# Gated cross-attention followed by a top-two routed expert feed-forward layer

A Trainium2 kernel in raw Bass, and a series of changes to it. Each change is traced through the code, then its result is given.

The kernel normalises and projects its inputs in four groups of four blocks, runs sixteen blocks of eight-head attention, and then runs 40 routed tiles of expert feed-forward. The attention loop is pipelined: step `k` starts block `k` and finishes work on blocks `k - 1` to `k - 3`. The tensor engine does matmuls and transposes, the scalar engine exponentials and copies out of PSUM, the vector engine maxima, normalisation and routing arithmetic, and GpSimd inverse roots, value scaling and indirect transfers. PSUM is split into eight banks: `score_ps` takes four, `pt_ps` two, and `ps_a` (`bank[6]`) and `ps_b` one each. Order between engines comes from counted semaphores that the producing instruction raises and the consumer awaits with `wait_ge` at a count computed from the block or tile.

## The inputs

The reference program's inputs, by name, type and shape:

~~~text
x: float32 [16, 128, 128]
ctx_2048: float32 [16, 128, 256]
mask_BxS2_fk1: float32 [16, 128]
g_xattn: float32 [1]
g_ffn: float32 [1]
L0_xattn_W_src: float32 [256, 256]
L0_xattn_b_src: float32 [256]
L0_xattn_W_tgt: float32 [128, 128]
L0_xattn_b_tgt: float32 [128]
L0_xattn_W_out: float32 [128, 256]
L0_xattn_b_out: float32 [128]
L0_ffn_w1: float32 [8, 352, 128]
L0_ffn_w2: float32 [8, 128, 352]
L0_ffn_w3: float32 [8, 352, 128]
L0_ffn_new_w1: float32 [1, 352, 128]
L0_ffn_new_w2: float32 [1, 128, 352]
L0_ffn_new_w3: float32 [1, 352, 128]
L0_ffn_gate_weight: float32 [8, 128]
L0_ffn_new_gate_weight: float32 [1, 128]
L0_ffn_gate_bias: float32 [1]
~~~

## The kernel

This version passes the check below. Parts that the changes do not touch are left out, as marked.

~~~python
from contextlib import ExitStack
import concourse.bass as bass
from concourse import mybir
ALU = mybir.AluOpType
ACT = mybir.ActivationFunctionType
AX = mybir.AxisListType
F32 = mybir.dt.float32
BF16 = mybir.dt.bfloat16
I32 = mybir.dt.int32
F32R = mybir.dt.float32r
P = 128
NB = 16
D = 128
FC = 2
H, HD = 8, 16
HP = 32
UN = 4
NG = NB // UN
GT = UN * P
NE, HID = 9, 352
CH = [0, 128, 224]
NC = len(CH)
KH_POOL, KH_DVE = 1, 2
HH, RH = H // 2, P // 2
NT = 2 * NB + NE - 1
TR = 8
PARTS = [slice(0, 4), slice(4, 8), slice(8, 12), slice(12, 14), slice(14, 16)]
RW = D + 2
C_ID, C_WEIGHT = D, D + 1
CAP = NB * P + P
EARLY = (TR, TR)
TILES = EARLY + (NT - sum(EARLY),)
PACK, SHIFT = TR // 2, NE
NOWHERE = 1 << 20
SCALE = HD ** -0.5
MASKED = -1.0e30
LN_EPS = 1e-5
TOP_EPS = 1e-20
KNEE = 8.0
FLOOR = -88.72
STRETCH = 1024.0
CONSTS = {"ident": P, "head_rows": HH, "experts": NE, "rows_below": P, "first_rows": NE, "first_ids": 2 * UN, "nowhere": 1}
ROW_CONSTS = {"first_tiles": NE, "experts_upto": NE * NE, "tiles": NT, "digits": NT}
ROUNDER = 1.5 * 2.0 ** 23
NCTX, WARM = 3, 24
def build(nc, x, ctxT, mask, maskT, g2, consts, row_consts, w_srcT, b_src, w_tgtT, b_tgt, w_outT, b_out,
          w13T, w2T, gateT, gate_b, x_rows, y_rows, out):
    with ExitStack() as ctx:
        def sb(name, shape, dt=F32):
            return ctx.enter_context(nc.sbuf_tensor(name, shape, dt))
        def ps(name, shape):
            return ctx.enter_context(nc.psum_tensor(name, shape, F32))
        def sem(name):
            return ctx.enter_context(nc.semaphore(name))
# ... lines 55 to 85 left out
        GZ = UN * NE
# ... lines 87 to 106 left out
        ids_in = sb("ids_in", [P, TR], I32)
        xg, xg_high, xg_low, ids, zero = sb("xg", [P, TR, RW]), sb("xg_high", [P, 2, P], F32R), sb("xg_low", [P, 2, P], F32R), sb("ids", [P, TR], I32), sb("zero", [P, 1], I32)
        flat = [t[:].rearrange("p a h t -> p (a h t)") for t in (probs, probsT)]
        gated, hid = (flat[0][:, i * 2 * HID:(i + 1) * 2 * HID].rearrange("p (r h) -> p r h", r=2) for i in range(2))
# ... lines 111 to 115 left out
        with ExitStack() as projections:
            mask_b, ctx_r, xn1, xn1T, kT = (projections.enter_context(nc.sbuf_tensor(n, shape, F32)) for n, shape in (
# ... lines 118 to 121 left out
        ps_a, ps_b = ps("ps_a", [P, GT]), ps("ps_b", [P, GT])
        bank = [score_ps[:, i // 2, UN * (i % 2):UN * (i % 2) + UN, :] for i in range(4)]
        bank += [pt_ps[:, 0, :, :], pt_ps[:, 1, :, :]]
        bank = [b.rearrange("p a t -> p (a t)") for b in bank] + [ps_a[:, :], ps_b[:, :]]
        ld_src, ld_first, ld_bias, ld_out, ld_mask, ld_gate, ld_row = (sem(n) for n in (
            "ld_src", "ld_first", "ld_bias", "ld_out", "ld_mask", "ld_gate", "ld_row"))
# ... lines 128 to 148 left out
        pt_a, pt_b, pt_copied, pv, o_copied = sem("pt_a"), sem("pt_b"), sem("pt_copied"), sem("pv"), sem("o_copied")
        o_turned, rdened, normed, ul_turned, ul_copied = (sem(n) for n in ("o_turned", "rdened", "normed", "ul_turned", "ul_copied"))
        o_mm, x2_done, eps_added, var2, rstd2, ln2 = (sem(n) for n in (
            "o_mm", "x2_done", "eps_added", "var2", "rstd2", "ln2"))
        lg_mm, lg_kept, lg_ready, sig_exp, route_chain = (sem(n) for n in (
            "lg_mm", "lg_kept", "lg_ready", "sig_exp", "route_chain"))
        ids_cast, ids_copied, kept, w_high, w_low = sem("ids_cast"), sem("ids_copied"), sem("kept"), sem("w_high"), sem("w_low")
        pad_set, chosen, ranked, ranks_kept, weighed, label_set, rows_known, table_set = (sem(n) for n in (
            "pad_set", "chosen", "ranked", "ranks_kept", "weighed", "label_set", "rows_known", "table_set"))
        x_turned, x_high, x_low, h1_mm, h3_mm, silu_done, hid_done = (sem(n) for n in (
            "x_turned", "x_high", "x_low", "h1_mm", "h3_mm", "silu_done", "hid_done"))
        hid_turned, hid_copied, y_mm, y_done, y_added = (sem(n) for n in ("hid_turned", "hid_copied", "y_mm", "y_done", "y_added"))
        block = ctx.enter_context(nc.Block())
        def turns(step):
            for k in range(NB + 1):
                step(k, k % UN, k // UN)
        def routed(k, r, at):
            group, rest = divmod(k - at, UN)
            return group if r == at % UN and 0 <= group < NG else None
        def on(k, lag):
            return 0 <= k - lag < NB
        def after(b, n):
            return b >= n
        def tile_turns(eng, step, between):
            for k in range(sum(EARLY)):
                step(k, k % TR, k // TR)
                between(k)
            with eng.Fori(sum(EARLY) // TR, NT // TR) as i:
                for r in range(TR):
                    step(i * TR + r, r, i)
            for k in range(NT, NT + 3):
                step(k, k % TR, k // TR)
        def has(k, lag):
            return not isinstance(k, int) or 0 <= k - lag < NT
        @block.sync
        def _(sp):
            def load_x(n):
                sp.dma_start(xs[:, n * UN:(n + 1) * UN, :], x[n * UN:(n + 1) * UN].rearrange("b t d -> t b d")).then_inc(ld_x[n], 16)
            def load_ctx(j):
                cols = slice(j * GT, (j + 1) * GT)
                sp.dma_start(ctx_r[:, j % NCTX, :, :], ctxT[:, :, cols]).then_inc(ld_ctx[j], 16)
            def load_mask(j):
                cols = slice(j * GT, (j + 1) * GT)
                sp.dma_start(mask_b[:, cols], mask[cols].partition_broadcast(P)).then_inc(ld_msk[j], 16)
            def load_w13(n):
                sp.dma_start(w13_low[:, 3 * n:3 * n + 3].bitcast(F32), w13T[3 * n:3 * n + 3].rearrange("e p a b -> p e a b")).then_inc(ld_w13[n], 16)
            load_x(0)
            load_ctx(0)
            sp.dma_start(w_src[:], w_srcT).then_inc(ld_src, 16)
            sp.dma_start(cst[:], consts).then_inc(ld_first, 16)
            sp.dma_start(w_tgt[:], w_tgtT).then_inc(ld_first, 16)
# ... lines 200 to 250 left out
        def _(act):
# ... lines 252 to 259 left out
            def norm(j):
                act.wait_ge(rstd1, j + 1)
                if j >= 2:
                    act.wait_ge(xn1_turned, j - 1)
                for b in range(UN):
                    at = j * UN + b
                    last = nc.scalar.activation(xn1[:, j % 2, b, :], xs[:, at, :], ACT.Identity, scale=rs1[:, at:at + 1], bias=off1[:, at:at + 1])
                last.then_inc(ln1, 1)
            def high(e):
                act.wait_ge(ld_w13[e // 3], 16)
                nc.scalar.copy(w13_high[:, e], w13_low[:, e].bitcast(F32)).then_inc(w_high, 1)
            norm(0)
            def scale_out():
                act.wait_ge(ld_out, 2 * 16)
                nc.scalar.activation(tgates[:], gates[:], ACT.Tanh).then_inc(act_chain, 1)
                act.wait_ge(act_chain, 1)
                nc.scalar.activation(w_outg[:], w_out[:], ACT.Copy, scale=tgates[:, 0:1]).then_inc(scaled_w, 1)
            def scale_bias():
                act.wait_ge(ld_res, 16)
                nc.scalar.activation(b_resg[:], b_res[:], ACT.Copy, scale=tgates[:, 0:1]).then_inc(scaled_w, 1)
# ... lines 280 to 297 left out
            def exps(k, r, half):
                act.wait_ge(lessened, 2 * k + half + 1)
                if after(k, 2):
                    act.wait_ge(pt_b, k - 1)
                for h in range(half * UN, (half + 1) * UN):
                    last = nc.scalar.activation(probs[:, r % 2, h, :], score_ps[:, r % 2, h, :], ACT.Exp,
                                                bias=less[:, r % 2, h:h + 1])
                last.then_inc(prob, 1)
            def step(k, r, i):
                if on(k, 1):
                    b, q = k - 1, (r - 1) % 2
                    if after(b, 2):
                        act.wait_ge(pv, b - 1)
                    act.wait_ge(pt_a, b + 1)
                    nc.scalar.copy(probsT[:, q, 0:UN, :], pt_ps[:, 0, :, :]).then_inc(pt_copied, 1)
                    act.wait_ge(pt_b, b + 1)
                    nc.scalar.copy(probsT[:, q, UN:H, :], pt_ps[:, 1, :, :]).then_inc(pt_copied, 1)
                if on(k, 2) or on(k, 3):
                    turned_back(k)
                if on(k, 0):
                    exps(k, r, 0)
                if on(k, 1):
                    b = k - 1
                    act.wait_ge(pv, b + 1)
                    if after(b, 2):
                        act.wait_ge(o_turned, b - 1)
                    nc.scalar.copy(oT[:, (r - 1) % 2, :, :], ps_a[:, 0:2 * P].rearrange("p (a t) -> p a t", a=2)).then_inc(o_copied, 1)
                if on(k, 0):
                    exps(k, r, 1)
                if k < 2:
                    high(7 + k)
                if routed(k, r, 6) is not None:
                    sigmoid_exps(routed(k, r, 6))
            def sigmoid_exps(g):
                act.wait_ge(lg_ready, g + 1)
                if g >= 1:
                    act.wait_ge(weighed, g)
                nc.scalar.activation(sigs[:], logits[:], ACT.Exp, scale=-1.0).then_inc(sig_exp, 1)
            def turned_back(k):
                act.wait_ge(ul_turned, k - 1)
                if k >= 4:
                    act.wait_ge(o_mm, min(k - 3, NB))
                low, high = 0 if on(k, 2) else 1, 2 if on(k, 3) else 1
                nc.scalar.copy(ulT[:, k % 2, low:high, :], ps_b[:, low * P:high * P].rearrange("p (a t) -> p a t", a=high - low)).then_inc(ul_copied, 1)
            turns(step)
            nc.scalar.preload_act_table(ACT.Silu)
            def tile(k, r, i):
                if has(k, 0):
                    act.wait_ge(x_turned, k + 1)
                    if not isinstance(k, int) or k >= 2:
                        act.wait_ge(h3_mm, k - 1)
                    nc.scalar.copy(xg_high[:, r % 2, :], bank[6][:, 0:P]).then_inc(x_high, 1)
                if has(k, 1):
                    t, q = k - 1, (r - 1) % 2
                    act.wait_ge(h1_mm, t + 1)
                    if not isinstance(t, int) or t >= 2:
                        act.wait_ge(hid_done, t - 1)
                    nc.scalar.activation(gated[:, q, :], bank[q][:, 0:HID], ACT.Silu).then_inc(silu_done, 1)
                if has(k, 3):
                    t, place = k - 3, (r - 3) % TR
                    turn = i if r >= 3 else i - 1
                    act.wait_ge(y_mm, t + 1)
                    if not isinstance(k, int) or t >= TR:
                        act.wait_ge(st_y[place], turn * 16)
                    nc.scalar.activation(yt[:, place, :], bank[5][:, 0:D], ACT.Copy, scale=xg[:, place, C_WEIGHT:C_WEIGHT + 1]).then_inc(y_done, 1)
                if has(k, 2):
                    t, q = k - 2, r % 2
                    act.wait_ge(hid_turned, t + 1)
                    if not isinstance(t, int) or t >= 2:
                        act.wait_ge(y_mm, t - 1)
                    nc.scalar.copy(hidT[:, q, :, :], bank[4][:, 0:NC * P].rearrange("p (c t) -> p c t", c=NC)).then_inc(hid_copied, 1)
            def between(k):
                if k == 0:
                    turned_back(NB + 1)
                if k == 2:
                    turned_back(NB + 2)
                if k == 3:
                    sigmoid_exps(NG - 1)
                    nc.scalar.preload_act_table(ACT.Silu)
            tile_turns(act, tile, between)
        @block.gpsimd
        def _(pool):
# ... lines 380 to 389 left out
            def rstd(j):
                here = slice(j * UN, (j + 1) * UN)
                pool.wait_ge(var1, j + 1)
                nc.gpsimd.tensor_tensor(rs1[:, here], ve1[:, here], minus_half[:], ALU.pow).then_inc(scale1, 1)
                nc.gpsimd.tensor_tensor(less1[:, here], mv1[:, here, 0], minus_one[:], ALU.mult).then_inc(scale1, 1)
                pool.wait_ge(scale1, 2 * j + 2)
                nc.gpsimd.tensor_tensor(off1[:, here], less1[:, here], rs1[:, here], ALU.mult).then_inc(rstd1, 1)
# ... lines 397 to 412 left out
            def step(k, r, i):
                if on(k, 0):
                    if after(k, UN):
                        pool.wait_ge(pv, k - UN + 1)
                    nc.gpsimd.tensor_tensor(v_cur[:, r, :, 0:HD + 1], vals[:, k, :, :], factors[:, k:k + 1, :].to_broadcast([P, H, HD + 1]), ALU.mult).then_inc(v_set, 1)
                if on(k, 3):
                    rstd2_of(k - 3)
                for p in range(UN):
                    if routed(k, r, 2 * UN + 1 + min(p, 2)) is not None:
                        scatter(routed(k, r, 2 * UN + 1 + min(p, 2)), p)
                if on(k, 3):
                    keep(k - 3)
            def keep(b):
                par, place = b // UN % 2, b % UN
                pool.wait_ge(ln2, b + 1)
                nc.gpsimd.tensor_copy(stage[:, par, 1, place, 0:D], stage[:, par, 0, place, 0:D]).then_inc(kept, 1)
            def rstd2_of(b):
                q = b % 2
                pool.wait_ge(var2, b + 1)
                nc.gpsimd.tensor_scalar(ve2[:, q:q + 1], mv2[:, q, 1:2], LN_EPS, None, ALU.add).then_inc(eps_added, 1)
                pool.wait_ge(eps_added, b + 1)
                nc.gpsimd.tensor_tensor(rs2[:, q:q + 1], ve2[:, q:q + 1], minus_half[:, 0:1], ALU.pow).then_inc(rstd2, 1)
# ... lines 435 to 449 left out
            def tile(k, r):
                pool.wait_ge(ids_cast, k + 1)
                nc.gpsimd.tensor_tensor(ids[:, r:r + 1], ids_in[:, r:r + 1], zero[:], ALU.add).then_inc(ids_copied, 1)
                pool.wait_ge(ids_copied, k + 1)
                pool.wait_ge(y_done, k + 1)
                pool.indirect_dma_start(y_rows[:, :], bass.IndirectOffsetOnAxis(ap=ids[:, r:r + 1], axis=0), yt[:, r, :], None,
                                        bounds_check=last_row, oob_is_err=False).then_inc(st_y[r], 16)
# ... lines 457 to 470 left out
        def _(dve):
            links = [0]
            def link(ins):
                links[0] += 1
                ins.then_inc(dve_chain, 1)
                dve.wait_ge(dve_chain, links[0])
# ... lines 477 to 480 left out
            def stats(j):
# ... lines 482 to 488 left out
                here = slice(j * UN, (j + 1) * UN)
                nc.vector.tensor_scalar(ve1[:, here], mv1[:, here, 1], LN_EPS, None, ALU.add).then_inc(var1, 1)
            def mask_bias(j):
                cols = slice(j * GT, (j + 1) * GT)
                nc.vector.tensor_scalar(bias_b[:, cols], mask_b[:, cols], 0.0, MASKED, ALU.is_equal, ALU.mult).then_inc(bias_set, 1)
            def from_consts():
                dve.wait_ge(ld_mask, 16)
                dve.wait_ge(ld_first, 2 * 16)
                nc.vector.tensor_copy(factors[:, :, 0:HD], mask_t[:].unsqueeze(2).to_broadcast([P, NB, HD]))
                nc.vector.tensor_scalar(factors[:, :, HD:HD + 1], mask_t[:].unsqueeze(2), 0.0, None, ALU.not_equal).then_inc(bias_set, 1)
                nc.vector.tensor_copy(rows_below[:], part["rows_below"])
                nc.vector.tensor_copy(placed[:, 1, UN, :], part["first_rows"])
# ... lines 501 to 505 left out
            def low(e):
                dve.wait_ge(w_high, e + 1)
                nc.vector.tensor_tensor(w13_low[:, e], w13_low[:, e].bitcast(F32), w13_high[:, e].bitcast(F32), ALU.subtract).then_inc(w_low, 1)
            def spread(j):
                dve.wait_ge(k_done, j + 2)
                for h in range(KH_POOL, KH_DVE):
                    last = nc.vector.tensor_scalar(kheads[:, h, j * GT:(j + 1) * GT], kT[:, j % 2, :], head_rows[:, h:h + 1], None, ALU.mult)
                last.then_inc(kh_dve, 1)
            for j in range(NG):
# ... lines 515 to 523 left out
                dve.wait_ge(kh_act, j + 1)
                nc.vector.scalar_tensor_tensor(kT[:, r, :], bank[1], b_key[:, 0:1], mask_b[:, cols], ALU.add, ALU.mult).then_inc(k_done, 1)
                dve.wait_ge(q_mm, j + 1)
                nc.vector.scalar_tensor_tensor(qT[:, cols], bank[2], b_qry[:, 0:1], mask_b[:, cols], ALU.add, ALU.mult).then_inc(q_done, 1)
                mask_bias(j)
                if j == 0:
# ... lines 530 to 534 left out
                dve.wait_ge(r_mm, j + 3)
                nc.vector.tensor_tensor(xs[:, here, :], bank[3].rearrange("p (b d) -> p b d", b=UN), xs[:, here, :], ALU.add).then_inc(r_done, 1)
                if j + 1 < NG:
                    spread(j)
# ... lines 539 to 541 left out
            LINKS = {"clamp": 1, "keys": 4, "choose": 3, "weigh": 4, "place": 2}
            def route_link(g, stage_name, ins):
                route_links[stage_name] = route_links.get(stage_name, 0) + 1
                before = sum(n for name, n in LINKS.items() if list(LINKS).index(name) < list(LINKS).index(stage_name))
                ins.then_inc(route_chain, 1)
                dve.wait_ge(route_chain, g * sum(LINKS.values()) + before + route_links[stage_name])
            def clamp(g):
                route_links.clear()
                dve.wait_ge(lg_kept, g + 1)
                nc.vector.tensor_scalar(logits[:, 0:GZ], z[:], FLOOR, None, ALU.max).then_inc(lg_ready, 1)
                route_link(g, "clamp", nc.vector.tensor_scalar(key[:].rearrange("p b e -> p (b e)"), z[:], FLOOR, KNEE, ALU.max, ALU.min))
                assert route_links["clamp"] == LINKS["clamp"]
# ... lines 554 to 578 left out
            def of_choices(v):
                return v.unsqueeze(1).to_broadcast([P, 2, GZ])
            flat_choices, flat_of, flat_slots = (t[:].rearrange("p c b e -> p c (b e)") for t in (choices, chosen_of, slots_of))
            def weigh(g):
# ... lines 583 to 591 left out
                nc.vector.scalar_tensor_tensor(stage[:, g % 2, :, :, C_WEIGHT], sel_sig[:], tgates[:, 1:2], total[:].unsqueeze(1).to_broadcast([P, 2, UN]),
                                               ALU.mult, ALU.mult).then_inc(weighed, 1)
                nc.vector.tensor_scalar(stage[:, g % 2, :, :, C_ID], part["first_ids"].rearrange("p (c b) -> p c b", c=2), 2.0 * UN * g, None, ALU.add)
                assert route_links["weigh"] == LINKS["weigh"]
            def place_rows(g):
                route_links.clear()
                dve.wait_ge(ranks_kept, g + 1)
                ranked_row = placed[:, g % 2, 0:UN, :].rearrange("p b e -> p (b e)")
                route_link(g, "place", nc.vector.tensor_tensor(flat_slots, flat_choices, of_choices(ranked_row), ALU.mult))
                route_link(g, "place", nc.vector.tensor_reduce(slot_f[:], slots_of[:], AX.X, ALU.add))
                assert route_links["place"] == LINKS["place"]
            def label_rows(g):
                nc.vector.tensor_copy(slot[:, g % 2], slot_f[:]).then_inc(label_set, 1)
            def maxima(k, r, half):
                here = slice(half * UN, (half + 1) * UN)
                dve.wait_ge(scores, 2 * k + half + 1)
                nc.vector.tensor_reduce(less[:, r % 2, here], score_ps[:, r % 2, here, :], AX.X, ALU.max, negate=True).then_inc(lessened, 1)
            def unturn(b, q):
                dve.wait_ge(o_turned, b + 1)
                turned = ps_b[:, 0:2 * P].rearrange("p (h c) -> p h c", h=H)
                nc.vector.reciprocal(rden[:, q, :], turned[:, :, HD]).then_inc(rdened, 1)
                dve.wait_ge(rdened, b + 1)
                if b >= 2:
                    dve.wait_ge(ul_turned, b - 1)
                nc.vector.tensor_tensor(upd[:, q, :].rearrange("p (h d) -> p h d", h=H), turned[:, :, 0:HD],
                                        rden[:, q, :].unsqueeze(2).to_broadcast([P, H, HD]), ALU.mult).then_inc(normed, 1)
            def norm2(b):
                q, par, place = b % 2, b // UN % 2, b % UN
                dve.wait_ge(rstd2, b + 1)
                if b >= 2 * UN:
                    dve.wait_ge(st_rows[place], (b // UN - 1) * 32)
                nc.vector.scalar_tensor_tensor(stage[:, par, 0, place, 0:D], xs[:, b, :], mv2[:, q, 0:1], rs2[:, q:q + 1].to_broadcast([P, D]),
                                               ALU.subtract, ALU.mult).then_inc(ln2, 1)
            def logits_of(g):
                dve.wait_ge(lg_mm, g * UN + UN)
                nc.vector.tensor_tensor(z[:].rearrange("p (b e) -> p b e", b=UN), ps_b[:, 3 * P:3 * P + GZ].rearrange("p (b e) -> p b e", b=UN),
                                        gate_bb[:].unsqueeze(1).to_broadcast([P, UN, NE]), ALU.add).then_inc(lg_kept, 1)
            def keep_ranks(g):
                dve.wait_ge(ranked, g + 1)
                nc.vector.tensor_tensor(placed[:, g % 2], ps_b[:, 3 * P + GZ:3 * P + 2 * GZ + NE].rearrange("p (b e) -> p b e", e=NE),
                                        placed[:, (g + 1) % 2, UN:UN + 1, :].to_broadcast([P, UN + 1, NE]), ALU.add).then_inc(ranks_kept, 1)
            def second(b):
                q = b % 2
                if b == 0:
                    dve.wait_ge(res_done, NG)
                dve.wait_ge(o_mm, b + 1)
                nc.vector.tensor_tensor(xs[:, b, :], ps_b[:, 2 * P:3 * P], xs[:, b, :], ALU.add).then_inc(x2_done, 1)
                dve.wait_ge(x2_done, b * 2 + 1)
                nc.vector.bn_stats(st2[:, q, :], xs[:, b, :]).then_inc(x2_done, 1)
                dve.wait_ge(x2_done, b * 2 + 2)
                if b >= 2:
                    dve.wait_ge(ln2, b - 1)
                nc.vector.bn_aggr(mv2[:, q, :], st2[:, q, :]).then_inc(var2, 1)
            def step(k, r, i):
                if on(k, 0):
                    maxima(k, r, 0)
                if on(k, 2):
                    unturn(k - 2, r % 2)
                if on(k, 3):
                    norm2(k - 3)
                if on(k, 0):
                    maxima(k, r, 1)
                if 2 + k < NE:
                    low(2 + k)
                if routed(k, r, UN + 3) is not None:
                    make_keys(routed(k, r, UN + 3))
                if routed(k, r, 2 * UN) is not None:
                    weigh(routed(k, r, 2 * UN))
                if k == 3 * UN + 1:
                    table_counts(0)
                if k == 3 * UN + 2:
                    table_rows(0)
                if on(k, 2):
                    dve.wait_ge(o_mm, k - 1)
                    if routed(k, r, UN + 2) is not None:
                        logits_of(routed(k, r, UN + 2))
                    if routed(k, r, 2 * UN) is not None:
                        keep_ranks(routed(k, r, 2 * UN))
                    second(k - 2)
                if routed(k, r, UN + 3) is not None:
                    choose(routed(k, r, UN + 3))
                if routed(k, r, 2 * UN) is not None:
                    place_rows(routed(k, r, 2 * UN))
                    label_rows(routed(k, r, 2 * UN))
                if routed(k, r, UN + 2) is not None:
                    clamp(routed(k, r, UN + 2))
            table_links = [0]
            def table_link(ins):
                table_links[0] += 1
                ins.then_inc(table_chain, 1)
                dve.wait_ge(table_chain, table_links[0])
            def table_span(n):
                return TILES[n], slice(0, TILES[n]), [1, TILES[n], NE]
            def table_counts(n):
                tiles, first, by_expert = table_span(n)
# ... lines 687 to 705 left out
                table_link(nc.vector.tensor_reduce(row_f[:, first], jumped[:, first], AX.X, ALU.add))
                nc.vector.scalar_tensor_tensor(digits[:, first], expert_f[:, first], NE - 1.0, part["digits"][0:1, first], ALU.min, ALU.mult)
                table_link(nc.vector.scalar_tensor_tensor(row_f[:, first], row_f[:, first], used[:, 0:1], part["tiles"][0:1, first], ALU.add, ALU.add))
                nc.vector.tensor_scalar(row_of[:, at:at + tiles], row_f[:, first], float(NE * CAP // P), float(P), ALU.min, ALU.mult).then_inc(rows_known, 1)
                table_link(nc.vector.tensor_reduce(packed_f[:, packs], digits[:, first].rearrange("p (n d) -> p n d", d=PACK), AX.X, ALU.add))
                nc.vector.tensor_copy(experts_packed[:, packs], packed_f[:, packs]).then_inc(table_set, 1)
            def table_used(n):
                tiles, first, by_expert = table_span(n)
                table_link(nc.vector.tensor_scalar(reach[:, 1:NE + 1], end[:], float(tiles), None, ALU.min))
                if n:
                    table_link(nc.vector.tensor_tensor(step_of[:], reach[:, 1:NE + 1], reach[:, 0:NE], ALU.subtract))
                    table_link(nc.vector.tensor_tensor(used[:, 0:NE], used[:, 0:NE], step_of[:], ALU.add))
                else:
                    table_link(nc.vector.tensor_tensor(used[:, 0:NE], reach[:, 1:NE + 1], reach[:, 0:NE], ALU.subtract))
            turns(step)
            unturn(NB - 1, 1)
            def tile(k, r, i):
                if has(k, 0):
                    dve.wait_ge(x_high, k + 1)
                    if not isinstance(k, int) or k >= 2:
                        dve.wait_ge(h3_mm, k - 1)
                    nc.vector.tensor_tensor(xg_low[:, r % 2, :], bank[6][:, 0:P], xg_high[:, r % 2, :].bitcast(F32), ALU.subtract).then_inc(x_low, 1)
                if has(k, 1):
                    t, q = k - 1, (r - 1) % 2
                    dve.wait_ge(silu_done, t + 1)
                    dve.wait_ge(h3_mm, t + 1)
                    if not isinstance(t, int) or t >= 2:
                        dve.wait_ge(hid_turned, t - 1)
                    nc.vector.tensor_tensor(hid[:, q, :], gated[:, q, :], bank[2 + q][:, 0:HID], ALU.mult).then_inc(hid_done, 1)
                if has(k, 3):
                    t, place = k - 3, (r - 3) % TR
                    turn = i if r >= 3 else i - 1
                    dve.wait_ge(ld_tile[place], turn * 16 + 16)
                    if not isinstance(k, int) or t >= TR:
                        dve.wait_ge(st_y[place], turn * 16)
                    nc.vector.tensor_copy(ids_in[:, place:place + 1], xg[:, place, C_ID:C_ID + 1]).then_inc(ids_cast, 1)
            def between(k):
# ... lines 743 to 775 left out
        def _(pe):
            pe.wait_ge(ones_set, 1)
            for n in range(WARM):
                nc.tensor.matmul(bank[5], ones[:], ones[:].unsqueeze(1).to_broadcast([P, UN, P]), start=True, stop=True)
            pe.wait_ge(ld_src, 16)
            for j in range(NG):
# ... lines 782 to 784 left out
                for b in range(UN):
                    for f in range(FC):
                        last = nc.tensor.matmul(bank[0][:, b * P:(b + 1) * P], ctx_r[:, here, f, b * P:(b + 1) * P], w_src[:, f, D:2 * D],
                                                start=(f == 0), stop=(f == FC - 1))
                last.then_inc(v_mm, 1)
# ... lines 790 to 797 left out
                for f in range(FC):
                    last = nc.tensor.matmul(bank[1], w_src[:, f, 0:D], ctx_r[:, here, f, :], start=(f == 0), stop=(f == FC - 1))
                last.then_inc(k_mm, 1)
                pe.wait_ge(xn1_copied, j + 2)
                pe.wait_ge(q_done, j + 1)
                nc.tensor.matmul(bank[2], w_tgt[:], xn1T[:, r, :], start=True, stop=True).then_inc(q_mm, 1)
                pe.wait_ge(scaled_w, 1)
                pe.wait_ge(r_done, j + 1)
                for b in range(UN):
                    last = nc.tensor.matmul(bank[3][:, b * P:(b + 1) * P], xn1T[:, r, b * P:(b + 1) * P], w_outg[:, 0, :], start=True, stop=True)
                last.then_inc(r_mm, 1)
            def score_products(k, r, pair, half):
                rows, heads = slice(half * RH, (half + 1) * RH), slice(2 * pair, 2 * pair + 2)
                nc.tensor.matmul(score_ps[:, r % 2, half * HH + 2 * pair:half * HH + 2 * pair + 2, :], qT[rows, k * P:(k + 1) * P],
                                 kheads[rows, heads, k * P:(k + 1) * P], start=(pair == 0), stop=False, tile_position=(half * RH, 0),
                                 skip_group_check=True)
            def score_bias(k, r, half):
                rows = slice(half * RH, (half + 1) * RH)
                nc.tensor.matmul(score_ps[:, r % 2, half * HH:(half + 1) * HH, :], share[rows, :],
                                 bias_b[rows, k * P:(k + 1) * P].unsqueeze(1).to_broadcast([RH, HH, P]),
                                 start=False, stop=True, tile_position=(half * RH, 0), skip_group_check=True).then_inc(scores, 1)
            def step(k, r, i):
                if k == 0:
                    pe.wait_ge(q_done, NG + 1)
                if k == 1:
                    pe.wait_ge(r_done, NG + 1)
                if isinstance(k, int) and k == UN:
                    pe.wait_ge(kh_pool, NG + 2)
                    pe.wait_ge(kh_dve, NG)
                    pe.wait_ge(kh_act, NG + 2)
                    pe.wait_ge(bias_set, 1 + NG)
                if on(k, 0):
                    if after(k, 2):
                        pe.wait_ge(prob, 2 * k - 2)
                    for pair in range(2):
                        for half in range(2):
                            score_products(k, r, pair, half)
                    for half in range(2):
                        score_bias(k, r, half)
                if on(k, 2):
                    turn_out(k - 2)
                if on(k, 1):
                    b, q = k - 1, (r - 1) % 2
                    for half, done in enumerate((pt_a, pt_b)):
                        pe.wait_ge(prob, 2 * b + half + 1)
                        if after(b, 1):
                            pe.wait_ge(pt_copied, b * 2 - 1 + half)
                        for h in range(UN):
                            last = nc.tensor.transpose(pt_ps[:, half, h, :], probs[:, q, half * UN + h, :], ident)
                        last.then_inc(done, 1)
                if on(k, 2) or on(k, 3):
                    turn_rows(k)
                if on(k, 1):
                    b, q, place = k - 1, (r - 1) % 2, (r - 1) % UN
                    pe.wait_ge(v_set, b + 1)
                    if after(b, 1):
                        pe.wait_ge(o_copied, b)
                    for h in range(H):
                        pe.wait_ge(pt_copied, b * 2 + 1 + h // UN) if h % UN == 0 else None
                        row = HP * (h % UN)
                        last = nc.tensor.matmul(ps_a[row:row + HP, (h // UN) * P:(h // UN + 1) * P], v_cur[:, place, h, :], probsT[:, q, h, :],
                                                start=True, stop=True, tile_position=(0, row))
                    last.then_inc(pv, 1)
                if on(k, 2) or on(k, 3):
                    gate_and_out(k)
            def rank(g):
                pe.wait_ge(chosen, g + 1)
                sel, at = both[:].rearrange("p b e -> p (b e)"), 3 * P + GZ
                nc.tensor.matmul(ps_b[:, at:at + GZ], rows_below[:], sel, start=True, stop=False, skip_group_check=True)
                for n in range(1, UN):
                    nc.tensor.matmul(ps_b[:, at + n * NE:at + GZ], ones[:], sel[:, 0:(UN - n) * NE], start=False, stop=(n == UN - 1), skip_group_check=True)
                for b in range(UN):
                    last = nc.tensor.matmul(ps_b[:, at + GZ:at + GZ + NE], ones[:], both[:, b, :], start=(b == 0), stop=(b == UN - 1), skip_group_check=True)
                last.then_inc(ranked, 1)
            def keep_busy(free_bank, times):
                for n in range(times):
                    nc.tensor.matmul(bank[free_bank], ones[:], ones[:].unsqueeze(1).to_broadcast([P, UN, P]), start=True, stop=True)
            def turn_out(b):
                if b == NB - 2:
                    keep_busy(2 * (b % 2), 3)
                pe.wait_ge(o_copied, b + 1)
                if b >= 1:
                    pe.wait_ge(x2_done, (b - 1) * 2 + 1)
                for a in range(2):
                    last = nc.tensor.transpose(ps_b[:, a * P:(a + 1) * P], oT[:, b % 2, a, :], ident)
                last.then_inc(o_turned, 1)
            def turn_rows(k):
                if on(k, 2):
                    if k >= 3 * UN and k % UN == 0:
                        keep_busy(2 * ((k - 1) % 2), 8 if k < NB else 5)
                    pe.wait_ge(normed, k - 1)
                    if routed(k, k % UN, 2 * UN) is not None:
                        rank(routed(k, k % UN, 2 * UN))
                    last = nc.tensor.transpose(ps_b[:, 0:P], upd[:, k % 2, :], ident)
                if on(k, 3):
                    b = k - 3
                    pe.wait_ge(ln2, b + 1)
                    if not on(k, 2):
                        pe.wait_ge(x2_done, NB * 2 - 1)
                    last = nc.tensor.transpose(ps_b[:, P:2 * P], stage[:, b // UN % 2, 0, b % UN, 0:D], ident)
                last.then_inc(ul_turned, 1)
            def gate_and_out(k):
                pe.wait_ge(ul_copied, k - 1)
                if on(k, 3):
                    at = 3 * P + (k - 3) % UN * NE
                    nc.tensor.matmul(ps_b[:, at:at + NE], ulT[:, k % 2, 1, :], gate_w[:], start=True, stop=True).then_inc(lg_mm, 1)
                if on(k, 2):
                    nc.tensor.matmul(ps_b[:, 2 * P:3 * P], ulT[:, k % 2, 0, :], w_outg[:, 1, :], start=True, stop=True).then_inc(o_mm, 1)
            pe.wait_ge(v_done, NG + 1)
            pe.wait_ge(k_done, NG + 1)
            pe.wait_ge(kh_pool, 2 + 2)
            pe.wait_ge(kh_dve, 2)
            pe.wait_ge(kh_act, 2 + 2)
            pe.wait_ge(bias_set, 1 + 2)
            pe.wait_ge(ld_gate, 2 * 16)
            turns(step)
            turn_out(NB - 1)
# ... lines 915 to 918 left out
            def unpack_next(i, n):
                pe.reg_load(late if n % 2 else early, experts_packed[0:1, bass.ds(i * 2 + n, 1)])
            def expert(at):
                if at not in unpacked:
                    pack = pe.snap(early if 0 <= at < PACK else late, min_val=0, max_val=SHIFT ** PACK - 1)
                    unpacked[at] = pe.snap(pack // SHIFT ** (at % PACK) % SHIFT)
                return unpacked[at]
            def hidden(dst, q, e, a):
                def of(w):
                    return w[:, bass.ds(e, 1), a, :].rearrange("p o h -> p (o h)")
                nc.tensor.matmul(dst[:, 0:HID], xg_low[:, q, :], of(w13_high), start=True, stop=False)
                nc.tensor.matmul(dst[:, 0:HID], xg_high[:, q, :], of(w13_low), start=False, stop=False)
                return nc.tensor.matmul(dst[:, 0:HID], xg_high[:, q, :], of(w13_high), start=False, stop=True)
            unpack_next(0, 0)
            def tile(k, r, i):
                if r == 0:
                    unpacked.clear()
                if has(k, 0):
                    if r % PACK == PACK - 1:
                        if isinstance(k, int) and r == TR - 1:
                            pe.wait_ge(table_set, i + 2)
                        unpack_next(i, r // PACK + 1)
                    pe.wait_ge(ld_tile[r], i * 16 + 16)
                    if not isinstance(k, int) or k >= 1:
                        pe.wait_ge(x_low, k)
                    nc.tensor.transpose(bank[6][:, 0:P], xg[:, r, 0:D], ident).then_inc(x_turned, 1)
                if has(k, 1):
                    t, q = k - 1, (r - 1) % 2
                    e = expert(r - 1)
                    pe.wait_ge(x_low, t + 1)
                    if not isinstance(t, int) or t >= 2:
                        pe.wait_ge(hid_done, t - 1)
                    hidden(bank[q], q, e, 0).then_inc(h1_mm, 1)
                    hidden(bank[2 + q], q, e, 1).then_inc(h3_mm, 1)
                if has(k, 3):
                    t3, q3 = k - 3, (r - 3) % 2
                    e3 = expert(r - 3)
                    pe.wait_ge(hid_copied, t3 + 1)
                    if not isinstance(t3, int) or t3 >= 1:
                        pe.wait_ge(y_done, t3)
                    for c in range(NC):
                        last = nc.tensor.matmul(bank[5][:, 0:D], hidT[:, q3, c, :], w2[:, bass.ds(e3, 1), c, :].rearrange("p o d -> p (o d)"),
                                                start=(c == 0), stop=(c == NC - 1))
                    last.then_inc(y_mm, 1)
                if has(k, 2):
                    t2, q2 = k - 2, r % 2
                    pe.wait_ge(hid_done, t2 + 1)
                    if not isinstance(t2, int) or t2 >= 1:
                        pe.wait_ge(hid_copied, t2)
                    for c, c0 in enumerate(CH):
                        last = nc.tensor.transpose(bank[4][:, c * P:(c + 1) * P], hid[:, q2, c0:c0 + P], ident)
                    last.then_inc(hid_turned, 1)
# ... lines 971 to 985 left out
def kernel(x, ctx_2048, mask_BxS2_fk1, g_xattn, g_ffn, L0_xattn_W_src, L0_xattn_b_src, L0_xattn_W_tgt, L0_xattn_b_tgt,
# ... lines 987 to 991 left out
    def split(a):
        return a.reshape(-1, P, a.shape[1]).transpose(1, 0, 2)
# ... lines 994 to 999 left out
    parts = {
# ... lines 1001 to 1009 left out
        "digits": np.tile(float(SHIFT) ** np.arange(PACK), NT // PACK),
# ... lines 1011 to 1035 left out
    args = [nc.dram_tensor(k, v.shape, mybir.dt.from_np(v.dtype), kind="ExternalInput").ap() for k, v in arrays.items()]
    out = nc.dram_tensor("out_0", (NB, P, D), F32, kind="ExternalOutput").ap()
    x_rows = nc.dram_tensor("x_rows", (NE * CAP + P, RW), F32).ap()
    y_rows = nc.dram_tensor("y_rows", (2 * NB * P, D), F32).ap()
# ... lines 1040 to 1043 left out
~~~

## The check

Each version is built for the chip and then run in the instruction-level simulator with its race detector on. The run must end, and the outputs must be finite and agree with the reference within bounds. A version can fail by a data race (a PSUM bank conflict among them), a semaphore race, a deadlock, NaN or inf, wrong values, a read of memory that it has not written, or a refusal by the build. The simulator fills memory that was never written with NaN and refuses most reads of bytes that still belong to an earlier tile.

## Change 1, to the kernel above

~~~diff
--- before.py
+++ after.py
@@ -167,6 +167,8 @@
             return group if r == at % UN and 0 <= group < NG else None
         def on(k, lag):
             return 0 <= k - lag < NB
+        def behind_choice(k):
+            return routed(k, k % UN, 2 * UN) is not None
         def after(b, n):
             return b >= n
         def tile_turns(eng, step, between):
@@ -178,6 +180,8 @@
                     step(i * TR + r, r, i)
             for k in range(NT, NT + 3):
                 step(k, k % TR, k // TR)
+        def rounds_on_dve(k):
+            return isinstance(k, int) and k == 4
         def has(k, lag):
             return not isinstance(k, int) or 0 <= k - lag < NT
         @block.sync
@@ -342,7 +346,7 @@
             turns(step)
             nc.scalar.preload_act_table(ACT.Silu)
             def tile(k, r, i):
-                if has(k, 0):
+                if has(k, 0) and not rounds_on_dve(k):
                     act.wait_ge(x_turned, k + 1)
                     if not isinstance(k, int) or k >= 2:
                         act.wait_ge(h3_mm, k - 1)
@@ -721,6 +725,10 @@
             unturn(NB - 1, 1)
             def tile(k, r, i):
                 if has(k, 0):
+                    if rounds_on_dve(k):
+                        dve.wait_ge(x_turned, k + 1)
+                        dve.wait_ge(h3_mm, k - 1)
+                        nc.vector.tensor_copy(xg_high[:, r % 2, :], bank[6][:, 0:P]).then_inc(x_high, 1)
                     dve.wait_ge(x_high, k + 1)
                     if not isinstance(k, int) or k >= 2:
                         dve.wait_ge(h3_mm, k - 1)
~~~

The change has the vector engine instead of the scalar engine write `xg_high` for the tile with `k == 4`, and adds the helpers `rounds_on_dve` and `behind_choice`, the latter uncalled. Two things are to be checked: whether `x_high` rises once per tile and in tile order with two engines incrementing it, and whether the vector engine's waits on `x_turned` and `h3_mm` cover its read of `bank[6]` and its write of `xg_high`.

`tile_turns` hands `tile` the plain integers 0 to 15 before its `Fori`, so `rounds_on_dve(k)` holds once, at `k == 4`. There the scalar engine skips its block and the vector engine's copy carries `.then_inc(x_high, 1)`. That copy is issued after tile 3's `dve.wait_ge(x_high, k + 1)`, a wait for 4. The scalar engine's next increment needs `x_turned` at 6. The transpose that raises it waits for `x_low` at 5, which the vector engine raises only behind its own wait for `x_high` at 5. The counts 4, 5 and 6 arrive in tile order, one per tile.

The copy reads `bank[6]` once `x_turned` is 5. The transpose of tile 4 had waited for `x_low` at 4, behind the scalar engine's read for tile 3. The next write of `bank[6]` needs `x_low` at 5, after both vector reads.

Slot 0 of `xg_high` was last read by `hidden` for tile 2, and `h3_mm` at 3 marks that tile's last group. Tile 3 already waited for the same 3, so that wait adds no stall.

Verdict: it passes the check.

Result: the version passed the check.

## Change 2, to the kernel above

~~~diff
--- before.py
+++ after.py
@@ -888,12 +888,14 @@
                     pe.wait_ge(normed, k - 1)
                     if routed(k, k % UN, 2 * UN) is not None:
                         rank(routed(k, k % UN, 2 * UN))
+                if on(k, 3):
+                    pe.wait_ge(ln2, k - 2)
+                    if not on(k, 2):
+                        pe.wait_ge(x2_done, NB * 2 - 1)
+                if on(k, 2):
                     last = nc.tensor.transpose(ps_b[:, 0:P], upd[:, k % 2, :], ident)
                 if on(k, 3):
                     b = k - 3
-                    pe.wait_ge(ln2, b + 1)
-                    if not on(k, 2):
-                        pe.wait_ge(x2_done, NB * 2 - 1)
                     last = nc.tensor.transpose(ps_b[:, P:2 * P], stage[:, b // UN % 2, 0, b % UN, 0:D], ident)
                 last.then_inc(ul_turned, 1)
             def gate_and_out(k):
~~~

In `turn_rows`, the change moves the waits on `ln2` and `x2_done` ahead of the transpose of `upd` into `ps_b`. Two things are to be checked: whether `ln2` can reach `k - 2` without anything that depends on that transpose or its `ul_turned` increment, and whether every access to `ps_b` by another engine is still ordered against both transposes.

Count `k - 2` of `ln2` comes from `norm2(k - 3)`, which, up to `k == 16`, the vector engine's step `k` calls ahead of `second(k - 2)`. Its `rstd2` count needs `var2` at `k - 2`, raised by `second(k - 3)` one step earlier. In the kernel above this wait already stands before `last.then_inc(ul_turned, 1)`, so `ln2` is reached without that increment. Only the transpose of `upd` is newly held, and where `on(k, 3)` is true it carries no increment of its own.

`ps_b` is 512 fp32 columns, one bank. `pe.wait_ge(normed, k - 1)` still precedes both transposes and covers the reads in `unturn(k - 2)`. `turn_out(k - 2)` has waited for `x2_done` at `(b - 1) * 2 + 1`, past the vector reads of step `k - 1`. `gate_and_out(k - 1)` has waited for `ul_copied` at `k - 2`, past the scalar read.

The next scalar read waits for `ul_turned`, raised by the last transpose. The Trainium skill's page "PSUM — Partial Sum Buffer" states that matmuls complete in program order, so the first transpose is finished too.

Verdict: it passes the check.

Result: the version passed the check.

## Change 3, on top of change 1

~~~diff
--- before.py
+++ after.py
@@ -167,8 +167,6 @@
             return group if r == at % UN and 0 <= group < NG else None
         def on(k, lag):
             return 0 <= k - lag < NB
-        def behind_choice(k):
-            return routed(k, k % UN, 2 * UN) is not None
         def after(b, n):
             return b >= n
         def tile_turns(eng, step, between):
@@ -866,6 +864,8 @@
                         last = nc.tensor.matmul(ps_a[row:row + HP, (h // UN) * P:(h // UN + 1) * P], v_cur[:, place, h, :], probsT[:, q, h, :],
                                                 start=True, stop=True, tile_position=(0, row))
                     last.then_inc(pv, 1)
+                if on(k, 2) and routed(k, r, 2 * UN) is not None:
+                    rank(routed(k, r, 2 * UN))
                 if on(k, 2) or on(k, 3):
                     gate_and_out(k)
             def rank(g):
~~~

The change adds a call of `rank` in the tensor engine's `step` before `gate_and_out`, keeps the call in `turn_rows`, and deletes the uncalled `behind_choice`. Two things are to be checked: whether the count of `ranked` still matches the `g + 1` that `keep_ranks` awaits, and whether the added matmuls into `ps_b` are ordered against the scalar engine's read of `ps_b` in `turned_back`.

`rank` ends with `last.then_inc(ranked, 1)`, and `routed(k, k % UN, 2 * UN)` names a group at `k` of 8, 12 and 16. Both calls now run there, so `ranked` is 2 after step 8, and `keep_ranks(1)` finds its 2 before group 1 is ranked. Before that call, step 12 of the vector engine runs `dve.wait_ge(o_mm, k - 1)`, and the tensor engine raises that count in `gate_and_out`, behind both calls. The surplus alone does not let that read go early.

At `k == 8`, `turn_rows` raises `ul_turned` to 7. `turned_back(8)` waits for that 7 and for `o_mm` at 5, then copies `ps_b` columns 0 to 255. Meanwhile the tensor engine runs the `pv` matmuls, which wait for `o_copied` at 7 and `pt_copied` at 15 and 16. The scalar engine raises all of these ahead of `turned_back(8)`.

The added `rank(0)` waits only for `chosen` at 1, already met by the first call, and writes from column 420. `pe.wait_ge(ul_copied, k - 1)` comes later, in `gate_and_out`. Read and write can therefore meet in one bank on the same partitions.

Verdict: it fails with a data race.

Result: the version failed with a data race.

~~~text
PsumBankConflict: PSUM bank conflict (core 0): Activation READ(ps_b) and the earlier PE WRITE(ps_b) both use PSUM bank 7, partitions 0-31, and nothing orders them: the earlier instruction is PE instruction #336 and engine Activation is only synchronized with PE instructions through #320. Two engines may not access one 2048-byte PSUM bank within the same 32-partition quadrant at the same time, reads included and whether or not their bytes overlap (here partitions 0-127 on PE and 0-127 on Activation): the bank is one single-ported RAM per partition and the hardware does not arbitrate. On trn2 the NEFF runs to completion and NRT reports TRAINIUM_NC_ERROR_TYPE_PSUM_COLLISION (NRT_EXEC_COMPLETED_WITH_ERR, code 1004), a colliding read can return corrupted data and a colliding Activation or DVE write is mostly dropped; measured for every pairing of a PE write, an Activation read or write and a DVE read or write in one block, clean across quadrants and across banks. Order the two with a semaphore wait, or put them on different banks. (neuron-cc's scheduler fences such pairs, in a pass concourse does not run; Tile serializes the accesses to each PSUM bank.)
[cut]
~~~

## Change 4, on top of change 1

~~~diff
--- before.py
+++ after.py
@@ -346,7 +346,7 @@
             turns(step)
             nc.scalar.preload_act_table(ACT.Silu)
             def tile(k, r, i):
-                if has(k, 0) and not rounds_on_dve(k):
+                if has(k, 0):
                     act.wait_ge(x_turned, k + 1)
                     if not isinstance(k, int) or k >= 2:
                         act.wait_ge(h3_mm, k - 1)
~~~

The change removes the `rounds_on_dve` exclusion from the scalar engine's `tile`, while the vector engine's copy into `xg_high` for that tile stays. Two things are to be checked: whether `x_high` still counts one increment per tile for the waits on `k + 1`, and whether all writes and reads of `xg_high` and reads of `bank[6]` by the two engines are ordered.

At `k == 4` both engines now issue a copy with `.then_inc(x_high, 1)`, so tiles 0 to 4 raise `x_high` six times. `dve.wait_ge(x_high, k + 1)` asks for 5 there, which either copy can complete. At tile 5 it asks for 6, which is met before the scalar engine has filled that tile's slot of `xg_high`. That early pass at tile 5 comes one tile after the fault below.

Both copies for tile 4 wait for `x_turned` at 5 and `h3_mm` at 3, then read `bank[6][:, 0:P]` and write slot 0 of `xg_high`. In its printed `tile` the vector engine has by then waited on the scalar engine for `x_high` at 4 and `silu_done` at 3, both raised in the scalar engine's tile 3. The scalar engine's copy waits for no signal of the vector copy.

`bank[6]` is `ps_a`, one bank across 128 partitions. The Trainium skill's page "PSUM — Partial Sum Buffer" states that a ScalarE read and a VectorE read of one bank and quadrant collide. The two reads are unordered, and so are the two writes that follow them.

Verdict: it fails with a data race.

Result: the version failed with a data race.

~~~text
PsumBankConflict: PSUM bank conflict (core 0): DVE READ(ps_a) and the earlier Activation READ(ps_a) both use PSUM bank 6, partitions 0-31, and nothing orders them: the earlier instruction is Activation instruction #256 and engine DVE is only synchronized with Activation instructions through #252. Two engines may not access one 2048-byte PSUM bank within the same 32-partition quadrant at the same time, reads included and whether or not their bytes overlap (here partitions 0-127 on Activation and 0-127 on DVE): the bank is one single-ported RAM per partition and the hardware does not arbitrate. On trn2 the NEFF runs to completion and NRT reports TRAINIUM_NC_ERROR_TYPE_PSUM_COLLISION (NRT_EXEC_COMPLETED_WITH_ERR, code 1004), a colliding read can return corrupted data and a colliding Activation or DVE write is mostly dropped; measured for every pairing of a PE write, an Activation read or write and a DVE read or write in one block, clean across quadrants and across banks. Order the two with a semaphore wait, or put them on different banks. (neuron-cc's scheduler fences such pairs, in a pass concourse does not run; Tile serializes the accesses to each PSUM bank.)
[cut]
~~~

## Change 5, on top of change 2

~~~diff
--- before.py
+++ after.py
@@ -885,9 +885,9 @@
                 if on(k, 2):
                     if k >= 3 * UN and k % UN == 0:
                         keep_busy(2 * ((k - 1) % 2), 8 if k < NB else 5)
-                    pe.wait_ge(normed, k - 1)
                     if routed(k, k % UN, 2 * UN) is not None:
                         rank(routed(k, k % UN, 2 * UN))
+                    pe.wait_ge(normed, k - 1)
                 if on(k, 3):
                     pe.wait_ge(ln2, k - 2)
                     if not on(k, 2):
@@ -896,6 +896,9 @@
                     last = nc.tensor.transpose(ps_b[:, 0:P], upd[:, k % 2, :], ident)
                 if on(k, 3):
                     b = k - 3
+                    pe.wait_ge(ln2, b + 1)
+                    if not on(k, 2):
+                        pe.wait_ge(x2_done, NB * 2 - 1)
                     last = nc.tensor.transpose(ps_b[:, P:2 * P], stage[:, b // UN % 2, 0, b % UN, 0:D], ident)
                 last.then_inc(ul_turned, 1)
             def gate_and_out(k):
~~~

In `turn_rows`, the change puts the wait on `normed` after the call of `rank`, and repeats the `ln2` and `x2_done` waits before the second transpose. Two things are to be checked: whether the `rank` matmuls into `ps_b` are ordered against the reads of `ps_b` in `unturn`, and whether the repeated waits ask only for counts already reached.

`turn_out(k - 2)` fills `ps_b[:, 0:2 * P]` and raises `o_turned` to `k - 1`. `unturn(k - 2)` waits for that count, reads those columns in its `reciprocal` and `tensor_tensor`, and raises `normed` to `k - 1`. The first `rank` call falls at `k == 8`. Between `turn_out(6)` and that call the tensor engine transposes `probs`, waiting for `prob` at 15 and 16 and `pt_copied` at 13 and 14, all scalar increments that rest on vector step 7 or earlier.

`turn_out(6)` itself waited for `x2_done` at 11, from `second(5)` in vector step 7, and `rank(0)` waits for `chosen` at 1, with `choose(0)` also called in step 7. `unturn(6)` belongs to step 8. `pe.wait_ge(normed, k - 1)` now follows the call, so the first matmul of `rank`, writing columns 420 to 455, can run during the `reciprocal`. All 512 columns of `ps_b` share one bank, so the two accesses race.

The repeated waits ask for `b + 1`, which equals `k - 2`, and for `x2_done` at 31 when `k` is 18. Both counts were reached on the same queue before, so this place holds.

Verdict: it fails with a data race.

Result: the version failed with a data race.

~~~text
PsumBankConflict: PSUM bank conflict (core 0): PE WRITE(ps_b) and the earlier DVE READ(ps_b) both use PSUM bank 7, partitions 0-31, and nothing orders them: the earlier instruction is DVE instruction #148 and engine PE is only synchronized with DVE instructions through #146. Two engines may not access one 2048-byte PSUM bank within the same 32-partition quadrant at the same time, reads included and whether or not their bytes overlap (here partitions 0-127 on DVE and 0-127 on PE): the bank is one single-ported RAM per partition and the hardware does not arbitrate. On trn2 the NEFF runs to completion and NRT reports TRAINIUM_NC_ERROR_TYPE_PSUM_COLLISION (NRT_EXEC_COMPLETED_WITH_ERR, code 1004), a colliding read can return corrupted data and a colliding Activation or DVE write is mostly dropped; measured for every pairing of a PE write, an Activation read or write and a DVE read or write in one block, clean across quadrants and across banks. Order the two with a semaphore wait, or put them on different banks. (neuron-cc's scheduler fences such pairs, in a pass concourse does not run; Tile serializes the accesses to each PSUM bank.)
[cut]
~~~

## Change 6, on top of change 1

~~~diff
--- before.py
+++ after.py
@@ -647,9 +647,11 @@
                     dve.wait_ge(ln2, b - 1)
                 nc.vector.bn_aggr(mv2[:, q, :], st2[:, q, :]).then_inc(var2, 1)
             def step(k, r, i):
+                if on(k, 2) and behind_choice(k):
+                    unturn(k - 2, r % 2)
                 if on(k, 0):
                     maxima(k, r, 0)
-                if on(k, 2):
+                if on(k, 2) and not behind_choice(k):
                     unturn(k - 2, r % 2)
                 if on(k, 3):
                     norm2(k - 3)
~~~

In steps where `behind_choice(k)` is true, the change makes the vector engine run `unturn(k - 2, r % 2)` before the first `maxima` instead of after it. Two things are to be checked: whether `o_turned` can reach `k - 1` without the `lessened` increments now issued later, and whether the `ul_turned` wait in `unturn` still protects `upd` and can be met at its new place.

`behind_choice(k)` is true at `k` of 8, 12 and 16. At 16 `on(k, 0)` is false, so the order changes only at 8 and 12. At 8, `unturn(6)` waits for `o_turned` at 7, raised by `turn_out(6)`. That needs `o_copied` at 7, which the scalar engine raises in its step 7 behind `exps(7, r, 0)` and `lessened` at 15. It also needs `x2_done` at 11, from `second(5)` in vector step 7. The scores ahead of it need `prob` at 14, from step 6. The increment now issued later is number 17, which none of these awaits; step 12 shifts every count alike.

`upd` slot 0 last held block 4, which `turn_rows(6)` transposed, raising `ul_turned` to 5. The wait `b - 1` is 5. In step 7 `second(5)` already waited for `o_mm` at 6, which the tensor engine raises behind the sixth `ul_turned`, so 5 has been reached.

The delayed `maxima(8, r, 0)` still has its scores: step 10 overwrites them only after `prob` at 18, and those `exps` wait for `lessened` at 17 and 18.

Verdict: it passes the check.

Result: the version passed the check.

## Change 7, on top of change 1

~~~diff
--- before.py
+++ after.py
@@ -866,6 +866,8 @@
                         last = nc.tensor.matmul(ps_a[row:row + HP, (h // UN) * P:(h // UN + 1) * P], v_cur[:, place, h, :], probsT[:, q, h, :],
                                                 start=True, stop=True, tile_position=(0, row))
                     last.then_inc(pv, 1)
+                if on(k, 2) and routed(k, r, 2 * UN) is not None:
+                    rank(routed(k, r, 2 * UN))
                 if on(k, 2) or on(k, 3):
                     gate_and_out(k)
             def rank(g):
@@ -894,8 +896,6 @@
                     if k >= 3 * UN and k % UN == 0:
                         keep_busy(2 * ((k - 1) % 2), 8 if k < NB else 5)
                     pe.wait_ge(normed, k - 1)
-                    if routed(k, k % UN, 2 * UN) is not None:
-                        rank(routed(k, k % UN, 2 * UN))
                     last = nc.tensor.transpose(ps_b[:, 0:P], upd[:, k % 2, :], ident)
                 if on(k, 3):
                     b = k - 3
~~~

The change moves the call of `rank` from `turn_rows`, after its wait on `normed`, to the tensor engine's `step`, after the `pv` increment and before `gate_and_out`. Two things are to be checked: whether the `rank` matmuls into `ps_b` are ordered against the scalar engine's read of `ps_b` in `turned_back`, and whether `ranked` can still be reached by `keep_ranks` without a cycle of waits.

The first group reaches `rank` at `k == 8`. There `turn_rows` waits for `normed` at 7, transposes into `ps_b` and raises `ul_turned` to 7. `turned_back(8)` on the scalar engine waits for that 7 and for `o_mm` at 5, then copies `ps_b` columns 0 to 255 into `ulT`. The tensor engine goes on to the `pv` matmuls, which wait for `o_copied` at 7, from scalar step 7, and `pt_copied` at 15 and 16, raised just ahead of `turned_back(8)`.

Next comes the moved `rank(0)`. Its only wait is `chosen` at 1, and `choose(0)` is called in vector step 7, ahead of the `unturn(6)` that supplied `normed` at 7. Its matmuls write columns 420 to 464. `pe.wait_ge(ul_copied, k - 1)`, the line that awaits the scalar copy, stands in `gate_and_out` after them. Columns differ, yet `ps_b` is one bank, so the copy and the writes are unordered within it.

No cycle of waits forms: `ranked` reaches 1, 2 and 3 for steps 8, 12 and 16, and `keep_ranks` runs behind `o_mm` at `k - 1`, raised after `rank`. The race remains.

Verdict: it fails with a data race.

Result: the version failed with a data race.

~~~text
PsumBankConflict: PSUM bank conflict (core 0): Activation READ(ps_b) and the earlier PE WRITE(ps_b) both use PSUM bank 7, partitions 0-31, and nothing orders them: the earlier instruction is PE instruction #328 and engine Activation is only synchronized with PE instructions through #312. Two engines may not access one 2048-byte PSUM bank within the same 32-partition quadrant at the same time, reads included and whether or not their bytes overlap (here partitions 0-127 on PE and 0-127 on Activation): the bank is one single-ported RAM per partition and the hardware does not arbitrate. On trn2 the NEFF runs to completion and NRT reports TRAINIUM_NC_ERROR_TYPE_PSUM_COLLISION (NRT_EXEC_COMPLETED_WITH_ERR, code 1004), a colliding read can return corrupted data and a colliding Activation or DVE write is mostly dropped; measured for every pairing of a PE write, an Activation read or write and a DVE read or write in one block, clean across quadrants and across banks. Order the two with a semaphore wait, or put them on different banks. (neuron-cc's scheduler fences such pairs, in a pass concourse does not run; Tile serializes the accesses to each PSUM bank.)
[cut]
~~~
